# A change to a kernel

A Trainium2 kernel in raw Bass. Each change is traced through the code before it is run; then its result is given, and at the end why.

## The inputs

From the reference program:

~~~python
kernel_name = 'mk_perceiver_d4_seqx_r4_d57b8e'
~~~

The reference program's inputs, by name, type and shape:

~~~text
x: float32 [1, 128, 256]
ctx_1024: float32 [1, 12544, 256]
fside_SxS2_0: float32 [128, 12544]
fside_BxS2_0: float32 [1, 12544]
mask_BxS2_ik0: int32 [1, 12544]
mask_Bx1x1xS2_fk0: float32 [1, 1, 1, 12544]
L0_xattn_q_w: float32 [256, 256]
L0_xattn_q_b: float32 [256]
L0_xattn_k_w: float32 [256, 256]
L0_xattn_k_b: float32 [256]
L0_xattn_v_w: float32 [256, 256]
L0_xattn_v_b: float32 [256]
L0_attn_Wq: float32 [256, 256]
L0_attn_bq: float32 [256]
L0_attn_Wk: float32 [256, 256]
L0_attn_bk: float32 [256]
L0_attn_Wv: float32 [256, 256]
L0_attn_bv: float32 [256]
L0_ffn_Wg: float32 [256, 16]
L0_ffn_bg: float32 [16]
L0_ffn_w1: float32 [16, 256, 256]
L0_ffn_b1: float32 [16, 1]
L0_ffn_w2: float32 [16, 256, 256]
L0_ffn_b2: float32 [16, 1]
L0_ffn_w3: float32 [16, 256, 256]
L0_ffn_b3: float32 [16, 1]
L1_xattn_Wk: float32 [256, 256]
L1_xattn_bk: float32 [256]
L1_xattn_Wv: float32 [256, 256]
L1_xattn_bv: float32 [256]
L1_xattn_Wq: float32 [256, 256]
L1_xattn_bq: float32 [256]
L1_xattn_Wo: float32 [256, 256]
L1_xattn_bo: float32 [256]
L1_attn_Wq: float32 [256, 256]
L1_attn_Wk: float32 [256, 256]
L1_attn_Wv: float32 [256, 256]
L1_attn_Wb: float32 [256, 4]
L1_attn_conv_q_w: float32 [256, 4]
L1_attn_conv_k_w: float32 [256, 4]
L1_attn_conv_v_w: float32 [256, 4]
L1_attn_ms_w3: float32 [256, 3]
L1_attn_ms_w15: float32 [256, 15]
L1_attn_ms_w31: float32 [256, 31]
L1_attn_kernel_mix_w: float32 [192, 64]
L1_attn_channel_mixer_w: float32 [256, 256]
L1_attn_fusion_w1: float32 [268, 512]
L1_attn_fusion_b1: float32 [512]
L1_attn_fusion_w2: float32 [512, 12]
L1_attn_fusion_b2: float32 [12]
L1_attn_o_norm_w: float32 [64]
L1_attn_Wo: float32 [256, 256]
L1_ffn_gate_w: float32 [256, 8]
L1_ffn_w1: float32 [8, 256, 512]
L1_ffn_b1: float32 [8, 512]
L1_ffn_ln1_g: float32 [8, 512]
L1_ffn_ln1_b: float32 [8, 512]
L1_ffn_w2: float32 [8, 512, 256]
L1_ffn_b2: float32 [8, 256]
L1_ffn_ln_g: float32 [256]
L1_ffn_ln_b: float32 [256]
L2_xattn_wq: float32 [256, 256]
L2_xattn_bq: float32 [256]
L2_xattn_wk: float32 [256, 256]
L2_xattn_bk: float32 [256]
L2_xattn_wv: float32 [256, 256]
L2_xattn_bv: float32 [256]
L2_xattn_wo: float32 [256, 256]
L2_xattn_bo: float32 [256]
L2_attn_W: float32 [256, 768]
L2_ffn_w1: float32 [256, 1024]
L2_ffn_b1: float32 [1024]
L2_ffn_w2: float32 [1024, 256]
L2_ffn_b2: float32 [256]
L3_xattn_Wq: float32 [256, 256]
L3_xattn_bq: float32 [256]
L3_xattn_Wk: float32 [256, 256]
L3_xattn_bk: float32 [256]
L3_xattn_Wv: float32 [256, 256]
L3_xattn_bv: float32 [256]
L3_xattn_Wo: float32 [256, 256]
L3_xattn_bo: float32 [256]
L3_attn_ln_w: float32 [256]
L3_attn_ln_b: float32 [256]
L3_attn_w_qkv: float32 [768, 256]
L3_attn_w_out: float32 [256, 256]
L3_ffn_centroids: float32 [8, 256]
L3_ffn_ln_g: float32 [8, 256]
L3_ffn_ln_b: float32 [8, 256]
L3_ffn_w1: float32 [8, 1024, 256]
L3_ffn_b1: float32 [8, 1024]
L3_ffn_w2: float32 [8, 256, 1024]
L3_ffn_b2: float32 [8, 256]
~~~

## The kernel

This version passes the check below. Parts that the changes do not touch are left out, as marked.

~~~python
from contextlib import ExitStack
import numpy as np
import concourse.bass as bass
from concourse import mybir
F32 = mybir.dt.float32
I32 = mybir.dt.int32
F32R = mybir.dt.float32r
ALU = mybir.AluOpType
ACT = mybir.ActivationFunctionType
AX = mybir.AxisListType.X
P = 128
D = 256
DC = D // P
NKEYS = 12544
HX = 16
HD = D // HX
HPC = P // HD
BIG = 1e30
class Module:
    def __init__(self, nc, name):
        self.nc, self.name, self.stack, self.sems = nc, name, ExitStack(), {}
    def sb(self, name, shape, dtype=F32):
        return self.stack.enter_context(self.nc.sbuf_tensor(f"{self.name}_{name}", shape, dtype))
    def ps(self, name, shape=(P, 512), dtype=F32):
        return self.stack.enter_context(self.nc.psum_tensor(f"{self.name}_{name}", list(shape), dtype))
    def sem(self, name):
        if name not in self.sems:
            self.sems[name] = self.nc.alloc_semaphore(f"{self.name}_{name}")
        return self.sems[name]
    def end(self):
        self.nc.clear_and_free_semaphores(list(self.sems.values()))
        self.nc.all_engine_barrier()
        self.stack.close()
KB = 512
NBLK = NKEYS // KB
TAIL = NKEYS - NBLK * KB
S_RING = 4
T_RING = 2
P_RING = 8
PT_RING = 8
PROJECT_STEPS = (2, 4, 10, 14)
PROJ_COPY_STEPS = (3, 5, 12, 15)
OT_COPY_STEP = 6
ADD_STEP = 9
TURN_LAG = 3
COPY_LAG = 2
OUT_STEP = 8
DRAIN = 10
VW = 32
DVE_COPIES = (1,)
def cross_attention(nc, st, name, w, mask_kind):
    m = Module(nc, name)
    sb, ps, sem = m.sb, m.ps, m.sem
    x, ident = st["x"], st["ident"]
    has_wo = "wo" in w
    xn = sb("xn", [P, D])
    stats = sb("stats", [P, 6])
# ... lines 58 to 73 left out
    v = sb("v", [P, 2, KB // P, HX, VW])
    raw = sb("raw", [P, 2, KB], I32 if mask_kind == "int" else F32) if mask_kind else None
    pad = sb("pad", [P, 2, KB]) if mask_kind == "two" else None
    mask = sb("mask", [P, 2, KB]) if mask_kind else None
    block_max = sb("block_max", [P, HX])
    neg_max = sb("neg_max", [P, 2, HX])
    max_step = sb("max_step", [P, HX])
    alpha = sb("alpha", [P, HX])
# ... lines 82 to 91 left out
    HIGH, LOW = 0, 1
    PRODUCTS = ((HIGH, HIGH), (LOW, HIGH), (HIGH, LOW))
    SLOT = 2 * HD
    ROWS = len(PRODUCTS) * SLOT
    STACKED = len(PRODUCTS) * (P // SLOT) * 16
    LAST = NBLK
    keys = lambda b: TAIL if isinstance(b, int) and b == LAST else KB
    def loads(b, odd):
        return b // 2 + 1 if isinstance(b, int) else (b - odd) // 2 + 1
    def in_register(eng, value):
        return value if isinstance(value, int) else eng.to_reg(value)
    def lagging(b, odd, step, lag):
        h = step - lag
        if h >= 0:
            return (b, odd, h) if h < HX else None
        return None if isinstance(b, int) and b == 0 or h < -HX else (b - 1, 1 - odd, h + HX)
    def over_blocks(eng, body, peeled=0):
        body(0, 0)
        body(1, 1)
        with eng.Fori(1, (NBLK - peeled) // 2) as pair:
            body(pair * 2, 0)
            body(pair * 2 + 1, 1)
        for b in range(NBLK - peeled, LAST + 1):
            body(b, b % 2)
    def copied(h):
        return "probT_copied_dve" if h % 4 in DVE_COPIES else "probT_copied_act"
    def copies(b, h):
        mine = [i for i in range(HX) if copied(i) == copied(h)]
        return b * len(mine) + len([i for i in mine if i <= h]) if h >= 0 else \
            b * len(mine) - len([i for i in mine if i - HX > h])
    def copy_turned(e, copy, b, odd, h):
        nk = keys(b)
        e.wait_ge(sem("turned"), b * HX + h + 1)
        if not (isinstance(b, int) and b == 0 and h < PT_RING):
            e.wait_ge(sem("valued"), b * 4 + h // 4 - 1)
        copy(probT[:, h % PT_RING, 0:nk], p_t[h % T_RING][:, 0:nk]).then_inc(sem(copied(h)), 1)
    with nc.Block() as block:
        @block.sync
        def _(e):
# ... lines 131 to 140 left out
            def load(b, odd):
                nk = keys(b)
                late = not (isinstance(b, int) and b < 2)
                if late:
                    e.wait_ge(sem("ctx_split"), b - 1)
                e.dma_start(ctx[:, odd, :, 0:nk], ctx_dram[:, :, bass.ds(b * KB, nk)]).then_inc(sem(f"ctx_loaded_{odd}"), 16)
                if mask_kind:
                    if late:
                        e.wait_ge(sem("mask_made"), b - 1)
                    src = w["mask"]
                    if mask_kind == "two":
                        e.dma_start(raw[:, odd, 0:nk], src[:, bass.ds(b * KB, nk)]).then_inc(sem(f"mask_loaded_{odd}"), 16)
                        e.dma_start(pad[:, odd, 0:nk], w["pad"][:, bass.ds(b * KB, nk)].broadcast_to([P, nk])).then_inc(sem(f"mask_loaded_{odd}"), 16)
                    else:
                        e.dma_start(raw[:, odd, 0:nk], src[:, bass.ds(b * KB, nk)].broadcast_to([P, nk])).then_inc(sem(f"mask_loaded_{odd}"), 16)
            def stack(dst, src, signal):
                for slot, part in enumerate(src):
                    for pair in range(P // SLOT):
                        rows = slice(pair * SLOT, (pair + 1) * SLOT)
                        e.dma_start(dst(slice(slot * SLOT, (slot + 1) * SLOT), pair), part(rows, pair)).then_inc(signal, 16)
            def stack_k(b, odd):
                nk = keys(b)
                split, used = in_register(e, b * 4 + 2), in_register(e, (b - 1) * HX)
                e.wait_ge(sem("proj_copied"), split)
                if not (isinstance(b, int) and b < 2):
                    e.wait_ge(sem("scored"), used)
                stack(lambda slot, pair: k_stack[slot, odd, pair::P // SLOT, 0:nk].bitcast(F32),
                      [lambda rows, pair, kp=kp: kT[rows, odd, kp, :, 0:nk].bitcast(F32) for _, kp in PRODUCTS],
                      sem(f"k_stacked_{odd}"))
            def body(b, odd):
                if not (isinstance(b, int) and b + 2 > LAST):
                    load(b + 2, odd)
                if not (isinstance(b, int) and b == LAST):
                    stack_k(b + 1, 1 - odd)
            load(0, 0)
# ... lines 176 to 184 left out
        def _(e):
# ... lines 186 to 188 left out
            def split_ctx(b, odd):
                nk = keys(b)
                e.wait_ge(sem(f"ctx_loaded_{odd}"), loads(b, odd) * 16)
                if not (isinstance(b, int) and b < 2):
                    used = in_register(e, (b - 1) * 4)
                    e.wait_ge(sem("v_ones"), 1)
                    e.wait_ge(sem("projected"), used)
                high, low = ctx_part[:, odd, HIGH, :, 0:nk], ctx_part[:, odd, LOW, :, 0:nk]
                e.tensor_copy(high, ctx[:, odd, :, 0:nk]).then_inc(sem("ctx_high"), 1)
                e.wait_ge(sem("ctx_high"), b + 1)
                e.tensor_tensor(low, ctx[:, odd, :, 0:nk], high.bitcast(F32), ALU.subtract).then_inc(sem("ctx_split"), 1)
            def make_mask(b, odd):
                nk = keys(b)
                e.wait_ge(sem(f"mask_loaded_{odd}"), loads(b, odd) * (32 if mask_kind == "two" else 16))
                if not (isinstance(b, int) and b < 2):
                    used = in_register(e, (b - 1) * HX)
                    e.wait_ge(sem("v_ones"), 1)
                    e.wait_ge(sem("maxed"), used)
                r, q = raw[:, odd, 0:nk], mask[:, odd, 0:nk]
                if mask_kind == "int":
                    i = e.tensor_scalar(q, r, 0.0, -BIG, ALU.is_gt, ALU.mult)
                elif mask_kind == "float":
                    i = e.tensor_scalar(q, r, -1e9, None, ALU.mult)
                else:
                    i = e.tensor_tensor(q, r, pad[:, odd, 0:nk], ALU.add)
                i.then_inc(sem("mask_made"), 1)
            def body(b, odd):
                if not (isinstance(b, int) and b == LAST):
                    split_ctx(b + 1, 1 - odd)
                if mask_kind:
                    make_mask(b, odd)
            split_ctx(0, 0)
            over_blocks(e, body)
        @block.tensor
        def _(e):
            e.wait_ge(sem("normed"), 1)
            for c in range(DC):
                i = e.transpose(p_t[0][:, c * P:(c + 1) * P], xn[:, c * P:(c + 1) * P], ident[:])
            i.then_inc(sem("xn_turned"), 1)
            def project(b, odd, part):
                nk = keys(b)
                if part == 0:
                    e.wait_ge(sem("ctx_split"), b + 1)
                if not (isinstance(b, int) and b == 0 and part == 0):
                    e.wait_ge(sem("proj_copied"), b * 4 + part)
                if part == 2 and not (isinstance(b, int) and b < 2):
                    e.wait_ge(sem("added"), b - 1)
                steps = [(a, c, c == 0 and a == PRODUCTS[0], c == DC - 1 and a == PRODUCTS[-1])
                         for a in PRODUCTS for c in range(DC)]
                if part < 2:
                    for (wp, cp), c, start, stop in steps:
                        i = e.matmul(p_proj[:, 0:nk], wk_part[:, wp, c, part * P:(part + 1) * P],
                                     ctx_part[:, odd, cp, c, 0:nk], start=start, stop=stop)
                if part >= 2:
                    for t in range(2):
                        k0 = ((part - 2) * 2 + t) * P
                        if k0 < nk:
                            for (wp, cp), c, start, stop in steps:
                                i = e.matmul(p_proj[:, t * D:(t + 1) * D], ctx_part[:, odd, cp, c, k0:k0 + P],
                                             wv_part[:, wp, c, :], start=start, stop=stop)
                i.then_inc(sem("projected"), 1)
            def scores(b, odd, h):
                nk = keys(b)
                if not (isinstance(b, int) and b == 0 and h < S_RING):
                    e.wait_ge(sem("exped"), b * HX + h - S_RING + 1)
                e.matmul(p_s[h % S_RING][:, 0:nk], q_stack[0:ROWS, h, :], k_stack[0:ROWS, odd, h // 2, 0:nk],
                         start=True, stop=True).then_inc(sem("scored"), 1)
            def turn(b, odd, h):
                nk = keys(b)
                e.wait_ge(sem("exped"), b * HX + h + 1)
                if not (isinstance(b, int) and b == 0 and h < T_RING):
                    e.wait_ge(sem(copied(h - T_RING)), copies(b, h - T_RING))
                for t in range(nk // P):
                    i = e.transpose(p_t[h % T_RING][:, t * P:(t + 1) * P], prob[:, h % P_RING, t * P:(t + 1) * P], ident[:])
                i.then_inc(sem("turned"), 1)
            def values(b, odd, g):
                nk = keys(b)
                if g == 0:
                    e.wait_ge(sem("proj_copied"), (b + 1) * 4)
                if g == 0 and not (isinstance(b, int) and b == 0):
                    e.wait_ge(sem("oT_copied"), b)
                for s in range(4):
                    if s in (max(DVE_COPIES), 3):
                        e.wait_ge(sem(copied(4 * g + s)), copies(b, 4 * g + s))
                for t in range(nk // P):
                    for s in range(4):
                        h = 4 * g + s
                        i = e.matmul(p_oT[VW * s:VW * s + VW, g * P:(g + 1) * P], v[:, odd, t, h, :],
                                     probT[:, h % PT_RING, t * P:(t + 1) * P], start=t == 0, stop=t == nk // P - 1)
                i.then_inc(sem("valued"), 1)
            def turn_out(b, projected):
                e.wait_ge(sem("oT_copied"), b + 1)
                e.wait_ge(sem("proj_copied"), projected)
                if not (isinstance(b, int) and b == 0):
                    e.wait_ge(sem("added"), b)
                for g in range(4):
                    i = e.transpose(p_proj[:, g * P:(g + 1) * P], oT[:, g, :], ident[:])
                i.then_inc(sem("o_turned"), 1)
            def behind(b, odd, step):
                at = lagging(b, odd, step, TURN_LAG)
                if at:
                    turn(*at)
                if step % 4 == 1:
                    at = lagging(b, odd, step, 9)
                    if at:
                        values(at[0], at[1], at[2] // 4)
                if step % HX == OUT_STEP:
                    at = lagging(b, odd, step, HX + OUT_STEP)
                    if at:
                        turn_out(at[0], 4 * NBLK + 4 if step > HX or isinstance(b, int) and b == LAST else 4 * b + 6)
            def body(b, odd):
                last = isinstance(b, int) and b == LAST
                for h in range(HX):
                    if h == 0:
                        e.wait_ge(sem(f"k_stacked_{odd}"), loads(b, odd) * STACKED)
                    scores(b, odd, h)
                    behind(b, odd, h)
                    if h in PROJECT_STEPS and not last:
                        project(b + 1, 1 - odd, PROJECT_STEPS.index(h))
            e.wait_ge(sem("q_weights"), 32)
            e.wait_ge(sem("xnT_copied"), 1)
            for oc in range(DC):
                for c in range(DC):
                    i = e.matmul(p_t[1][:, oc * P:(oc + 1) * P], wq[:, c, oc * P:(oc + 1) * P], xnT[:, c, :],
                                 start=c == 0, stop=c == DC - 1)
            i.then_inc(sem("q_made"), 1)
            e.wait_ge(sem("kv_split"), 2)
            for part in range(4):
                project(0, 0, part)
            e.wait_ge(sem("q_stacked"), STACKED)
            over_blocks(e, body)
            for step in range(HX, HX + DRAIN):
                behind(LAST, LAST % 2, step)
            if has_wo:
                e.wait_ge(sem("o_final"), 1)
# ... lines 324 to 332 left out
        def _(e):
            e.wait_ge(sem("stats"), 2)
            e.activation(rstd[:, 0:1], rstd[:, 1:2], ACT.Sqrt).then_inc(sem("root"), 1)
            def copy_proj(b, odd, part):
                nk = keys(b)
                e.wait_ge(sem("projected"), b * 4 + part + 1)
                if part < 2:
                    e.activation(kT[:, odd, HIGH, part, 0:nk], p_proj[:, 0:nk], ACT.Identity,
                                 bias=bias_k[:, part:part + 1]).then_inc(sem("k_high"), 1)
                    return
                else:
                    t0 = (part - 2) * 2
                    nt = min(2, max(nk // P - t0, 0))
                    if nt:
                        i = e.activation(v[:, odd, t0:t0 + nt, :, 0:HD],
                                         p_proj[:, 0:nt * D].rearrange("p (t h d) -> p t h d", t=nt, h=HX), ACT.Copy)
                    else:
                        i = e.nop()
                i.then_inc(sem("proj_copied"), 1)
            def body(b, odd):
                first, last = isinstance(b, int) and b == 0, isinstance(b, int) and b == LAST
                nk = keys(b)
                for h in range(HX):
                    e.wait_ge(sem("maxed"), b * HX + h + 1)
                    if not (first and h < P_RING):
                        e.wait_ge(sem("turned"), b * HX + h - P_RING + 1)
                    e.activation(prob[:, h % P_RING, 0:nk], p_s[h % S_RING][:, 0:nk], ACT.Exp,
                                 bias=neg_max[:, odd, h:h + 1]).then_inc(sem("exped"), 1)
                    if h in PROJ_COPY_STEPS and not last:
                        copy_proj(b + 1, 1 - odd, PROJ_COPY_STEPS.index(h))
                    behind(b, odd, h)
            def behind(b, odd, step):
                if step % HX == 2:
                    at = lagging(b, odd, step, HX + 2)
                    if at:
                        rise(at[0])
                at = lagging(b, odd, step, COPY_LAG)
                if at and at[2] % 4 not in DVE_COPIES:
                    copy_turned(e, e.copy, *at)
            def rise(b):
                e.wait_ge(sem("stepped"), b + 1)
                if not (isinstance(b, int) and b == 0):
                    e.wait_ge(sem("scaled"), b)
                e.activation(alpha[:], max_step[:], ACT.Exp).then_inc(sem("alpha"), 1)
# ... lines 377 to 382 left out
            over_blocks(e, body)
            for step in range(HX, HX + DRAIN):
                behind(LAST, LAST % 2, step)
        @block.vector
        def _(e):
            e.bn_stats(stats[:], x[:]).then_inc(sem("bn"), 1)
            e.memset(acc[:], 0.0).then_inc(sem("acc_zero"), 1)
            e.memset(neg_max[:], BIG).then_inc(sem("acc_zero"), 1)
            e.wait_ge(sem("bn"), 1)
            e.bn_aggr(mean_var[:], stats[:]).then_inc(sem("stats"), 1)
# ... lines 393 to 399 left out
            e.tensor_copy(xnT[:].rearrange("p c n -> p (c n)"), p_t[0][:, 0:D]).then_inc(sem("xnT_copied"), 1)
            def k_low(b, odd, part):
                nk = keys(b)
                e.wait_ge(sem("k_high"), b * 2 + part + 1)
                e.scalar_tensor_tensor(kT[:, odd, LOW, part, 0:nk], p_proj[:, 0:nk], bias_k[:, part:part + 1],
                                       kT[:, odd, HIGH, part, 0:nk].bitcast(F32), ALU.add,
                                       ALU.subtract).then_inc(sem("proj_copied"), 1)
# ... lines 407 to 424 left out
            for part in range(2):
                k_low(0, 0, part)
            e.wait_ge(sem("acc_zero"), 2)
            def body(b, odd):
                first, last = isinstance(b, int) and b == 0, isinstance(b, int) and b == LAST
                nk = keys(b)
                if mask_kind:
                    e.wait_ge(sem("mask_made"), b + 1)
                for h in range(HX):
                    made = in_register(e, b * HX + h + 1)
                    if mask_kind:
                        e.wait_ge(sem("acc_zero"), 2)
                    e.wait_ge(sem("scored"), made)
                    s = p_s[h % S_RING][:, 0:nk]
                    if mask_kind:
                        e.tensor_tensor_reduce(s, s, mask[:, odd, 0:nk], 1.0, -3e38, ALU.add, ALU.max,
                                               block_max[:, h:h + 1]).then_inc(sem("head_maxed"), 1)
                    else:
                        e.tensor_reduce(block_max[:, h:h + 1], s, AX, ALU.max).then_inc(sem("head_maxed"), 1)
                    e.wait_ge(sem("head_maxed"), b * HX + h + 1)
                    e.scalar_tensor_tensor(neg_max[:, odd, h:h + 1], block_max[:, h:h + 1], -1.0,
                                           neg_max[:, 1 - odd, h:h + 1], ALU.mult, ALU.min).then_inc(sem("maxed"), 1)
                    if h in PROJ_COPY_STEPS[0:2] and not last:
                        k_low(b + 1, 1 - odd, PROJ_COPY_STEPS.index(h))
                    behind(b, odd, h)
                if not first:
                    e.wait_ge(sem("alpha"), b)
                e.wait_ge(sem("maxed"), (b + 1) * HX)
                e.tensor_tensor(max_step[:], neg_max[:, odd, :], neg_max[:, 1 - odd, :], ALU.subtract).then_inc(sem("stepped"), 1)
            def behind(b, odd, step):
                if step % HX == OT_COPY_STEP:
                    at = lagging(b, odd, step, HX + OT_COPY_STEP)
                    if at:
                        copy_oT(at[0])
                if step % HX == ADD_STEP:
                    at = lagging(b, odd, step, HX + ADD_STEP)
                    if at:
                        accumulate(at[0])
                at = lagging(b, odd, step, COPY_LAG)
                if at and at[2] % 4 in DVE_COPIES:
                    copy_turned(e, e.tensor_copy, *at)
            def copy_oT(b):
                e.wait_ge(sem("valued"), (b + 1) * 4)
                if not (isinstance(b, int) and b == 0):
                    e.wait_ge(sem("o_turned"), b)
                e.tensor_copy(oT[:].rearrange("p g n -> p (g n)"), p_oT[:]).then_inc(sem("oT_copied"), 1)
            def accumulate(b):
                e.wait_ge(sem("alpha"), b + 1)
                if not (isinstance(b, int) and b == 0):
                    e.wait_ge(sem("added"), b)
                a = acc[:, :, 0:HD + 1]
                e.tensor_tensor(a, a, alpha[:].unsqueeze(2).broadcast_to([P, HX, HD + 1]), ALU.mult).then_inc(sem("scaled"), 1)
                e.wait_ge(sem("scaled"), b + 1)
                e.wait_ge(sem("o_turned"), b + 1)
                e.tensor_tensor(a, a, p_proj[:].rearrange("p (h d) -> p h d", h=HX)[:, :, 0:HD + 1], ALU.add).then_inc(sem("added"), 1)
            over_blocks(e, body)
            for step in range(HX, HX + DRAIN):
                behind(LAST, LAST % 2, step)
            e.wait_ge(sem("added"), LAST + 1)
            e.reciprocal(rsum[:], acc[:, :, HD]).then_inc(sem("rsum"), 1)
# ... lines 485 to 501 left out
def chain(e, sem):
    count = [0]
    def link(i):
        count[0] += 1
        i.then_inc(sem, 1)
        e.wait_ge(sem, count[0])
    return link
def norm_scratch(m, tag):
    return m.sb(f"{tag}_stats", [P, 6]), m.sb(f"{tag}_mean_var", [P, 2]), m.sb(f"{tag}_rstd", [P, 2])
def norm_vector(e, m, link, tag, scratch, src, out, eps=1e-5):
    stats, mean_var, rstd = scratch
    link(e.bn_stats(stats[:], src))
    link(e.bn_aggr(mean_var[:], stats[:]))
    e.tensor_scalar(rstd[:, 1:2], mean_var[:, 1:2], eps, None, ALU.add).then_inc(m.sem(f"{tag}_var"), 1)
    e.wait_ge(m.sem(f"{tag}_root"), 1)
    link(e.reciprocal(rstd[:, 1:2], rstd[:, 0:1]))
    e.tensor_scalar(out, src, mean_var[:, 0:1], rstd[:, 1:2], ALU.subtract, ALU.mult).then_inc(m.sem(f"{tag}_normed"), 1)
def norm_scalar(e, m, tag, scratch):
    rstd = scratch[2]
    e.wait_ge(m.sem(f"{tag}_var"), 1)
    e.activation(rstd[:, 0:1], rstd[:, 1:2], ACT.Sqrt).then_inc(m.sem(f"{tag}_root"), 1)
def turn_chunks(e, ident, bank, src, chunks=DC):
    for c in range(chunks):
        i = e.transpose(bank[:, c * P:(c + 1) * P], src[:, c * P:(c + 1) * P], ident[:])
    return i
def project_turned(e, bank, w, xT, chunks_out=DC, at=0):
    for oc in range(chunks_out):
        for c in range(DC):
            i = e.matmul(bank[:, at + oc * P:at + (oc + 1) * P], w[:, c, oc * P:(oc + 1) * P], xT[:, c, :],
                         start=c == 0, stop=c == DC - 1)
    return i
def project_rows(e, out, xT, w, chunks=DC):
    for c in range(chunks):
        i = e.matmul(out, xT[:, c, :], w[:, c, :], start=c == 0, stop=c == chunks - 1)
    return i
def chunked(w):
    return w.rearrange("(c p) n -> p c n", p=P)
def one_head_attention(nc, st, name, w, kind):
    m = Module(nc, name)
    sb, ps, sem = m.sb, m.ps, m.sem
# ... lines 542 to 557 left out
    with nc.Block() as block:
        @block.sync
        def _(e):
            for t, src in loads:
                e.dma_start(t[:], src).then_inc(sem("weights"), 16)
# ... lines 563 to 588 left out
        def _(e):
# ... lines 590 to 596 left out
            i.then_inc(sem("k_copied"), 1)
            if not columns:
                e.wait_ge(sem("v_made"), 1)
                e.copy(v[:], p_v[:, 0:D]).then_inc(sem("v_copied"), 1)
# ... lines 601 to 603 left out
        def _(e):
# ... lines 605 to 621 left out
            else:
                link(e.tensor_tensor(s[:], p_s[:, 0:P], mask[:], ALU.mult))
                link(e.tensor_scalar(zero[:], s[:], 0.0, -9e15, ALU.is_equal, ALU.mult))
                link(e.tensor_tensor(s[:], s[:], zero[:], ALU.add))
            link(e.tensor_reduce(top[:], s[:], AX, ALU.max))
            e.tensor_scalar(low[:], top[:], -1.0, None, ALU.mult).then_inc(sem("low"), 1)
            e.wait_ge(sem("exped"), 1)
# ... lines 629 to 639 left out
def token_choice_experts(nc, st, name, w):
    m = Module(nc, name)
    sb, ps, sem = m.sb, m.ps, m.sem
    x, ident = st["x"], st["ident"]
    E, K, RING = 16, 64, 4
# ... lines 645 to 656 left out
    with nc.Block() as block:
        @block.sync
        def _(e):
            for t, src in ((wg, chunked(w["wg"])), (bg, w["bg"]), (b12, w["b12"]), (b3, w["b3"])):
                e.dma_start(t[:], src).then_inc(sem("gate_weights"), 16)
            for x_ in range(E):
                if x_ >= RING:
                    e.wait_ge(sem("y_made"), x_ - RING + 1)
                for t, src in ((w1, w["w1"]), (w2, w["w2"]), (w3, w["w3"])):
                    e.dma_start(t[:, x_ % RING, :, :], chunked(src[x_])).then_inc(sem(f"expert_loaded_{x_ % RING}"), 16)
# ... lines 667 to 721 left out
        def _(e):
# ... lines 723 to 728 left out
            link(e.tensor_scalar(logits[:], p_g[0:E, 0:P], bg[:, 0:1], None, ALU.add))
            link(e.tensor_reduce(top[:], logits[:], AX, ALU.max))
            e.tensor_scalar(low[:], top[:], -1.0, None, ALU.mult).then_inc(sem("low"), 1)
            e.wait_ge(sem("exped"), 1)
            link(e.reciprocal(inv[:], total[:]))
            link(e.tensor_scalar(prob[:], prob[:], inv[:, 0:1], None, ALU.mult))
            for k in range(K // 8):
                src = prob if k == 0 else left
                link(e.max(best[:], src[:]))
                link(e.match_replace(left[:], best[:], src[:], -1.0))
            link(e.tensor_scalar(left[:], left[:], 0.0, None, ALU.is_lt))
# ... lines 740 to 750 left out
def top_two_experts(nc, st, name, w):
    m = Module(nc, name)
    sb, ps, sem = m.sb, m.ps, m.sem
    x, ident = st["x"], st["ident"]
    E, H = 8, 512
    HC = H // P
# ... lines 757 to 776 left out
    with nc.Block() as block:
        @block.sync
        def _(e):
            small = ((gate, chunked(w["gate"])), (b1, w["b1"]), (g1, w["g1"]), (b1n, w["b1n"]), (b2, w["b2"]),
                     (out_g, w["out_g"]), (out_b, w["out_b"]))
            for t, src in small:
                e.dma_start(t[:], src).then_inc(sem("small_weights"), 16)
            for x_ in range(E):
                e.dma_start(w1[:, x_], chunked(w["w1"][x_])).then_inc(sem(f"w1_loaded_{x_}"), 16)
            for x_ in range(E):
                e.dma_start(w2[:, x_], chunked(w["w2"][x_])).then_inc(sem(f"w2_loaded_{x_}"), 16)
        @block.gpsimd
        def _(e):
            e.memset(ones[:], 1.0).then_inc(sem("constants"), 1)
            for k in range(E):
                e.memset(gates[:, E + k:E + k + 1], -1.0 - k).then_inc(sem("constants"), 1)
            for k in range(8):
                e.memset(wanted[:, k:k + 1], -1.0 - k).then_inc(sem("constants"), 1)
# ... lines 795 to 814 left out
            def second(x_):
                e.wait_ge(sem("activated"), x_ + 1)
                e.wait_ge(sem(f"w2_loaded_{x_}"), 16)
                if x_ >= 2:
                    e.wait_ge(sem("y_added"), x_ - 1)
                project_rows(e, p_y[x_ % 2][:, 0:D], a[:, x_ % 2], w2[:, x_], HC).then_inc(sem("y_made"), 1)
# ... lines 821 to 849 left out
        def _(e):
# ... lines 851 to 855 left out
            link(e.tensor_copy(logits[:], p_g[:, 0:E]))
            link(e.tensor_reduce(low[:], logits[:], AX, ALU.max))
            e.tensor_scalar(low[:], low[:], -1.0, None, ALU.mult).then_inc(sem("low"), 1)
            e.wait_ge(sem("exped"), 1)
# ... lines 860 to 900 left out
TAPS = (3, 15, 31)
LEAD = max(TAPS) - 1
def delta_rule_attention(nc, st, name, w):
    m = Module(nc, name)
    sb, ps, sem = m.sb, m.ps, m.sem
    x, ident = st["x"], st["ident"]
    NH, HW = 4, 64
    LEVELS = 7
    H2 = 2 * D
    HC = H2 // P
    G = 3 * NH
# ... lines 912 to 935 left out
    AT, BT = sb("AT", [P, NH, P]), sb("BT", [P, NH, P])
    X, XT, Y = sb("X", [P, NH, P]), sb("XT", [P, NH, P]), sb("Y", [P, NH, P])
# ... lines 938 to 946 left out
    o, part, oss, oinv = sb("o", [P, NH, HW]), sb("part", [P, NH, HW]), sb("oss", [P, NH]), sb("oinv", [P, 2, NH])
# ... lines 948 to 956 left out
    ALL = 16 * len(loads)
    def half(h):
        return slice(HW * (h % 2), HW * (h % 2) + HW), h // 2
    with nc.Block() as block:
        @block.sync
        def _(e):
            for t, src in loads:
                e.dma_start(t, src).then_inc(sem("weights"), 16)
        @block.gpsimd
        def _(e):
            e.memset(pre[:, :, :, 0:3], 0.0).then_inc(sem("pads"), 1)
            e.memset(vpad[:, :, 0:LEAD], 0.0).then_inc(sem("pads"), 1)
# ... lines 969 to 1068 left out
        def _(e):
# ... lines 1070 to 1074 left out
            for i in range(3):
# ... lines 1076 to 1087 left out
                e.wait_ge(sem("convolved_part"), 2 * (i + 1))
                e.nop().then_inc(sem("convolved"), 1)
            for i in range(3):
                e.wait_ge(sem("sigmoids"), i + 1)
# ... lines 1092 to 1102 left out
            link(e.tensor_copy(branch[:, 2].rearrange("p a b -> p (a b)"), bank[5][:, 0:D]))
            e.nop().then_inc(sem("branch_copied"), 1)
            e.wait_ge(sem("roots"), 1)
            link(e.reciprocal(scl[:], root[:]))
            n8 = nat[:, 0:2].rearrange("p i h d -> p (i h) d")
            link(e.tensor_tensor(n8, n8, scl[:].unsqueeze(2).broadcast_to([P, 2 * NH, HW]), ALU.mult))
            e.nop().then_inc(sem("rows_ready"), 1)
            e.wait_ge(sem("beta_done"), 1)
            over = beta[:].unsqueeze(2).broadcast_to([P, NH, HW])
            e.tensor_tensor(kb[:], nat[:, 1], over, ALU.mult).then_inc(sem("rows_ready"), 1)
            link(e.tensor_tensor(vb[:], branch[:, 2], over, ALU.mult))
            e.nop().then_inc(sem("rows_ready"), 1)
            for n, (dst, out) in enumerate(((AT, 2), (locT, 6))):
                e.wait_ge(sem("products"), n + 1)
# ... lines 1117 to 1126 left out
            for level in range(LEVELS):
                link(e.tensor_tensor(BT[:], AT[:], below[:, level, :].unsqueeze(1).broadcast_to([P, NH, P]), ALU.mult))
                e.nop().then_inc(sem("B_masked"), 1)
                e.wait_ge(sem("BX_made"), level + 1)
                e.tensor_copy(flat(Y), bank[4][:]).then_inc(sem("BX_copied"), 1)
# ... lines 1132 to 1134 left out
                link(e.tensor_tensor(flat(XT), flat(XT), bank[0][:], ALU.subtract))
                e.nop().then_inc(sem("X_updated"), 1)
            e.wait_ge(sem("u_made"), 1)
            e.tensor_copy(flat(u), bank[4][:, 0:D]).then_inc(sem("u_copied"), 1)
            for s, (n, t) in enumerate(zip(TAPS, taps)):
                for j in range(n):
# ... lines 1141 to 1146 left out
                    e.wait_ge(sem("ms_taps"), 2 * (sum(TAPS[:s]) + j + 1))
            e.nop().then_inc(sem("ms_made"), 1)
            e.wait_ge(sem("delta_made"), 1)
            link(e.tensor_copy(branch[:, 1].rearrange("p a b -> p (a b)"), bank[5][:, 0:D]))
# ... lines 1151 to 1153 left out
            link(e.tensor_scalar(absmean[:], absmean[:], 1.0 / HW, None, ALU.mult))
            e.nop().then_inc(sem("means_made"), 1)
            e.wait_ge(sem("means_turned"), 1)
            e.tensor_copy(absT[:], bank[6][0:G, 0:P]).then_inc(sem("absT_copied"), 1)
# ... lines 1158 to 1184 left out
STEP = 256.0
MAGIC = 1.5 * 2.0 ** 23
def rounded_ffn(nc, st, name, w):
    m = Module(nc, name)
    sb, ps, sem = m.sb, m.ps, m.sem
    x, ident = st["x"], st["ident"]
    F = 1024
    FC = F // P
# ... lines 1193 to 1203 left out
    with nc.Block() as block:
        @block.sync
        def _(e):
            for t, src in ((w1, chunked(w["w1"])), (w2, chunked(w["w2"])), (b1, w["b1"]), (b2, w["b2"])):
                e.dma_start(t[:], src).then_inc(sem("weights"), 16)
        @block.gpsimd
        def _(e):
            e.memset(ones[:], 1.0).then_inc(sem("ones"), 1)
# ... lines 1212 to 1229 left out
        def _(e):
            norm_scalar(e, m, "ln", scratch)
            for k in range(2):
                e.wait_ge(sem("piece_ends"), k + 1)
                e.activation(y[:, k, :], left[:, k, :], ACT.Gelu).then_inc(sem("gelus"), 1)
        @block.vector
        def _(e):
# ... lines 1237 to 1240 left out
            def rounded(dst, src):
                link(e.tensor_scalar(dst, src, STEP, MAGIC, ALU.mult, ALU.add))
                link(e.tensor_scalar(dst, dst, MAGIC, 1.0 / STEP, ALU.subtract, ALU.mult))
# ... lines 1244 to 1260 left out
            rounded(hT[:].rearrange("p c n -> p (c n)"), c[:])
            e.nop().then_inc(sem("h_done"), 1)
            e.wait_ge(sem("out_made"), 1)
            rounded(out[:], p_o[:, 0:D])
            e.tensor_tensor(x[:], x[:], out[:], ALU.add)
    m.end()
def window_attention(nc, st, name, w):
    m = Module(nc, name)
    sb, ps, sem = m.sb, m.ps, m.sem
    x, ident = st["x"], st["ident"]
    NH, HW = 4, 64
# ... lines 1272 to 1289 left out
    with nc.Block() as block:
        @block.sync
        def _(e):
            for t, src in loads:
                e.dma_start(t[:], src).then_inc(sem("weights"), 16)
        @block.tensor
        def _(e):
# ... lines 1297 to 1315 left out
            for h in range(NH):
                i = e.matmul(p_o[:, h * HW:(h + 1) * HW], probT[:, h, :], v[:, h * HW:(h + 1) * HW], start=True, stop=True)
            i.then_inc(sem("valued"), 1)
            e.wait_ge(sem("o_done"), 1)
            turn_chunks(e, ident, p_t, o[:].rearrange("p h d -> p (h d)")).then_inc(sem("o_turned"), 1)
# ... lines 1321 to 1323 left out
        def _(e):
            norm_scalar(e, m, "ln", scratch)
            norm_scalar(e, m, "ln2", scratch2)
            e.wait_ge(sem("v_made"), 1)
            e.copy(v[:], p_v[:, 0:D]).then_inc(sem("v_copied"), 1)
            e.wait_ge(sem("low"), 1)
            for h in range(NH):
                e.activation(prob[:, h, :], s[:, h, :], ACT.Exp, bias=low[:, h:h + 1],
                             accum_out=total[:, h:h + 1]).then_inc(sem("exped"), 1)
        @block.vector
        def _(e):
# ... lines 1335 to 1347 left out
            H = HW // 2
# ... lines 1349 to 1363 left out
            link(e.reciprocal(inv[:], total[:]))
            e.wait_ge(sem("valued"), 1)
            e.tensor_tensor(o[:], p_o[:, 0:D].rearrange("p (h d) -> p h d", h=NH),
                            inv[:].unsqueeze(2).broadcast_to([P, NH, HW]), ALU.mult).then_inc(sem("o_done"), 1)
# ... lines 1368 to 1373 left out
def nearest_expert(nc, st, name, w):
    m = Module(nc, name)
    sb, ps, sem = m.sb, m.ps, m.sem
    x, ident = st["x"], st["ident"]
    E, F, RING = 8, 1024, 4
    FC = F // P
# ... lines 1380 to 1396 left out
        def _(e):
            for t, src in small:
                e.dma_start(t[:], src).then_inc(sem("small_weights"), 16)
            for x_ in range(E):
                if x_ >= RING:
                    e.wait_ge(sem("y_made"), x_ - RING + 1)
                e.dma_start(w1[:, x_ % RING], chunked(w["w1"][x_])).then_inc(sem(f"expert_loaded_{x_ % RING}"), 16)
                e.dma_start(w2[:, x_ % RING], chunked(w["w2"][x_])).then_inc(sem(f"expert_loaded_{x_ % RING}"), 16)
# ... lines 1405 to 1413 left out
            def first(x_):
                e.wait_ge(sem(f"expert_loaded_{x_ % RING}"), 32 * (x_ // RING + 1))
                e.wait_ge(sem("xe_made"), x_ + 1)
                if x_ >= 2:
                    e.wait_ge(sem("h_low"), x_ - 1)
                    e.wait_ge(sem("h_high"), x_ - 1)
                project_turned(e, p_h[x_ % 2], w1[:, x_ % RING], xe[:, x_ % 2], FC).then_inc(sem("h_made"), 1)
            def second(x_):
                e.wait_ge(sem("h_low"), x_ + 1)
                e.wait_ge(sem("h_high"), x_ + 1)
                if x_ >= 2:
                    e.wait_ge(sem("y_added"), x_ - 1)
                project_rows(e, p_y[x_ % 2][:, 0:D], h[:, x_ % 2], w2[:, x_ % RING], FC).then_inc(sem("y_made"), 1)
# ... lines 1427 to 1437 left out
        def _(e):
            for k in range(E):
                e.memset(aff[:, E + k:E + k + 1], -3.0e38 - k * 1e36).then_inc(sem("fillers"), 1)
            for k in range(8):
                e.memset(wanted[:, k:k + 1], -3.0e38 - k * 1e36).then_inc(sem("fillers"), 1)
# ... lines 1443 to 1466 left out
            def affine(x_):
                if x_ >= 2:
                    e.wait_ge(sem("h_made"), x_ - 1)
                for c in range(DC):
                    i = e.tensor_scalar(xe[:, x_ % 2, c, :], xhT[:, c, :], g[:, x_, c:c + 1], b[:, x_, c:c + 1],
                                        ALU.mult, ALU.add)
                i.then_inc(sem("xe_made"), 1)
            def add_y(x_):
                e.wait_ge(sem("y_made"), x_ + 1)
                if x_:
                    e.wait_ge(sem("y_added"), x_)
                e.scalar_tensor_tensor(x[:], p_y[x_ % 2][:, 0:D], weight[:, x_:x_ + 1], x[:],
                                       ALU.mult, ALU.add).then_inc(sem("y_added"), 1)
# ... lines 1480 to 1516 left out
        def _(e):
            e.dma_start(st["x"][:], a["x"]).then_inc(m.sem("loaded"), 16)
            e.dma_start(st["ident"][:], a["c_ident"]).then_inc(m.sem("loaded"), 16)
            e.dma_start(st["head_rows"][:], a["c_head_rows"]).then_inc(m.sem("loaded"), 16)
            e.wait_ge(m.sem("loaded"), 48)
    def L0_xattn():
        cross_attention(nc, st, "L0x", {"ctxT": a["ctxT"], "mask": a["mask_BxS2_ik0"], "wq": a["L0_xattn_q_w"],
                        "bq": a["L0_xattn_q_b"], "wk": a["L0_xattn_k_w"], "bk": a["L0_xattn_k_b"],
                        "wv": a["L0_xattn_v_w"], "bv": a["L0_xattn_v_b"]}, "int")
    def L1_xattn():
        cross_attention(nc, st, "L1x", {"ctxT": a["ctxT"], "mask": a["fside_SxS2_0"], "pad": a["fside_BxS2_0"],
                        "wq": a["L1_xattn_Wq"], "bq": a["L1_xattn_bq"], "wk": a["L1_xattn_Wk"],
                        "bk": a["L1_xattn_bk"], "wv": a["L1_xattn_Wv"], "bv": a["L1_xattn_bv"],
                        "wo": a["L1_xattn_Wo"], "bo": a["L1_xattn_bo"]}, "two")
    def L2_xattn():
        cross_attention(nc, st, "L2x", {"ctxT": a["ctxT"], "wq": a["L2_xattn_wq"], "bq": a["L2_xattn_bq"],
                        "wk": a["L2_xattn_wk"], "bk": a["L2_xattn_bk"], "wv": a["L2_xattn_wv"],
                        "bv": a["L2_xattn_bv"], "wo": a["L2_xattn_wo"], "bo": a["L2_xattn_bo"]}, None)
    def L3_xattn():
        cross_attention(nc, st, "L3x", {"ctxT": a["ctxT"], "mask": a["mask_Bx1x1xS2_fk0"], "wq": a["L3_xattn_Wq"],
                        "bq": a["L3_xattn_bq"], "wk": a["L3_xattn_Wk"], "bk": a["L3_xattn_bk"],
                        "wv": a["L3_xattn_Wv"], "bv": a["L3_xattn_bv"], "wo": a["L3_xattn_Wo"],
                        "bo": a["L3_xattn_bo"]}, "float")
    def L0_attn():
        one_head_attention(nc, st, "L0a", {"wq": a["L0_attn_Wq"], "bq": a["L0_attn_bq"], "wk": a["L0_attn_Wk"],
                           "bk": a["L0_attn_bk"], "wv": a["L0_attn_Wv"], "bv": a["L0_attn_bv"],
                           "mask": a["c_after"]}, "columns")
    def L2_attn():
        qkv = [a["L2_attn_W"][:, i * D:(i + 1) * D] for i in range(3)]
        one_head_attention(nc, st, "L2a", {"wq": qkv[0], "wk": qkv[1], "wv": qkv[2], "mask": a["c_upper"]}, "upper")
    def L0_ffn():
        token_choice_experts(nc, st, "L0f", {"wg": a["L0_ffn_Wg"], "bg": a["L0_ffn_bg"], "b12": a["L0_ffn_b12"],
                             "b3": a["L0_ffn_b3"], "w1": a["L0_ffn_w1"], "w2": a["L0_ffn_w2"], "w3": a["L0_ffn_w3"]})
    def L1_attn():
        w = {n: a[f"L1_attn_{n}"] for n in ("Wq", "Wk", "Wv", "Wb", "Wo", "short", "ms3", "ms15", "ms31", "mix")}
        w.update(mixer=a["L1_attn_channel_mixer_w"], fw1=a["L1_attn_fusion_w1"], fb1=a["L1_attn_fusion_b1"],
                 fw2=a["L1_attn_fusion_w2"], fb2=a["L1_attn_fusion_b2"], onorm=a["L1_attn_o_norm_w"],
                 below=a["c_below"], causalT=a["c_upper"])
        delta_rule_attention(nc, st, "L1a", w)
    def L1_ffn():
        top_two_experts(nc, st, "L1f", {"gate": a["L1_ffn_gate_w"], "w1": a["L1_ffn_w1"], "b1": a["L1_ffn_b1"],
                        "g1": a["L1_ffn_ln1_g"], "b1n": a["L1_ffn_ln1_b"], "w2": a["L1_ffn_w2"],
                        "b2": a["L1_ffn_b2"], "out_g": a["L1_ffn_ln_g"], "out_b": a["L1_ffn_ln_b"]})
    def L2_ffn():
        rounded_ffn(nc, st, "L2f", {n: a[f"L2_ffn_{n}"] for n in ("w1", "b1", "w2", "b2")})
    def L3_attn():
        window_attention(nc, st, "L3a", {"ln_w": a["L3_attn_ln_w"], "ln_b": a["L3_attn_ln_b"],
                         "wqkv": a["L3_attn_w_qkv"], "wo": a["L3_attn_w_out"], "cos": a["c_cos"],
                         "sin": a["c_sin"], "mask": a["c_window"]})
    def L3_ffn():
        nearest_expert(nc, st, "L3f", {"cent": a["L3_ffn_centroids"], "g": a["L3_ffn_ln_g"], "b": a["L3_ffn_ln_b"],
                       "w1": a["L3_ffn_w1"], "b1": a["L3_ffn_b1"], "w2": a["L3_ffn_w2"], "b2": a["L3_ffn_b2"]})
# ... lines 1569 to 1576 left out
        def _(e):
            e.dma_start(a["out"], st["x"][:]).then_inc(m.sem("stored"), 16)
            e.wait_ge(m.sem("stored"), 16)
    m.end()
def lay_out(inputs):
# ... lines 1582 to 1584 left out
    T = lambda v: np.ascontiguousarray(np.swapaxes(v, -1, -2))
# ... lines 1586 to 1642 left out
def kernel(**inputs):
    import concourse.bacc as bacc
    from concourse.bass_utils import run_bass_kernel_spmd
    nc = bacc.Bacc("TRN2", target_bir_lowering=False, num_devices=1)
    arrays = lay_out(inputs)
    a = {n: nc.dram_tensor(f"in_{n}", list(v.shape), mybir.dt.from_np(v.dtype), kind="ExternalInput").ap()
         for n, v in arrays.items()}
    a["out"] = nc.dram_tensor("out_x", [P, D], F32, kind="ExternalOutput").ap()
    build(nc, a)
    r = run_bass_kernel_spmd(nc, [{f"in_{n}": v for n, v in arrays.items()}], core_ids=[0])
    return r.results[0]["out_x"].reshape(1, P, D)
~~~

## The check

Each version is built for the chip and then run in the instruction-level simulator with its race detector on. The run must end, and the outputs must be finite and agree with the reference within bounds. A version can fail by a data race, a semaphore race, a deadlock, NaN or inf, wrong values, a read of memory that it has not written, or a refusal by the build. The simulator fills memory that was never written with NaN and refuses most reads of bytes that still belong to an earlier tile.

## Change 1, to the kernel above

~~~diff
--- before.py
+++ after.py
@@ -38,8 +38,9 @@
 T_RING = 2
 P_RING = 8
 PT_RING = 8
-PROJECT_STEPS = (2, 4, 10, 14)
-PROJ_COPY_STEPS = (3, 5, 12, 15)
+PROJECT_STEPS = {0: ((0, 1),), 3: ((1, 1),), 10: ((2, 0),), 11: ((2, 1),), 13: ((3, 0),), 14: ((3, 1),)}
+PROJ_COPY_STEPS = (1, 4, 12, 15)
+K_LOW_STEPS = (1, 5)
 OT_COPY_STEP = 6
 ADD_STEP = 9
 TURN_LAG = 3
@@ -201,7 +202,7 @@
                 nk = keys(b)
                 e.wait_ge(sem(f"mask_loaded_{odd}"), loads(b, odd) * (32 if mask_kind == "two" else 16))
                 if not (isinstance(b, int) and b < 2):
-                    used = in_register(e, (b - 1) * HX)
+                    used = in_register(e, (b - 1) * (HX // 2))
                     e.wait_ge(sem("v_ones"), 1)
                     e.wait_ge(sem("maxed"), used)
                 r, q = raw[:, odd, 0:nk], mask[:, odd, 0:nk]
@@ -225,13 +226,14 @@
             for c in range(DC):
                 i = e.transpose(p_t[0][:, c * P:(c + 1) * P], xn[:, c * P:(c + 1) * P], ident[:])
             i.then_inc(sem("xn_turned"), 1)
-            def project(b, odd, part):
+            def project(b, odd, part, half=None):
                 nk = keys(b)
+                halves = (0, 1) if half is None or part < 2 else (half,)
                 if part == 0:
                     e.wait_ge(sem("ctx_split"), b + 1)
-                if not (isinstance(b, int) and b == 0 and part == 0):
+                if 0 in halves and not (isinstance(b, int) and b == 0 and part == 0):
                     e.wait_ge(sem("proj_copied"), b * 4 + part)
-                if part == 2 and not (isinstance(b, int) and b < 2):
+                if part == 2 and 0 in halves and not (isinstance(b, int) and b < 2):
                     e.wait_ge(sem("added"), b - 1)
                 steps = [(a, c, c == 0 and a == PRODUCTS[0], c == DC - 1 and a == PRODUCTS[-1])
                          for a in PRODUCTS for c in range(DC)]
@@ -240,13 +242,18 @@
                         i = e.matmul(p_proj[:, 0:nk], wk_part[:, wp, c, part * P:(part + 1) * P],
                                      ctx_part[:, odd, cp, c, 0:nk], start=start, stop=stop)
                 if part >= 2:
-                    for t in range(2):
+                    i = None
+                    for t in halves:
                         k0 = ((part - 2) * 2 + t) * P
                         if k0 < nk:
                             for (wp, cp), c, start, stop in steps:
                                 i = e.matmul(p_proj[:, t * D:(t + 1) * D], ctx_part[:, odd, cp, c, k0:k0 + P],
                                              wv_part[:, wp, c, :], start=start, stop=stop)
-                i.then_inc(sem("projected"), 1)
+                if 1 in halves:
+                    if i is None:
+                        e.nop().then_inc(sem("projected"), 1)
+                    else:
+                        i.then_inc(sem("projected"), 1)
             def scores(b, odd, h):
                 nk = keys(b)
                 if not (isinstance(b, int) and b == 0 and h < S_RING):
@@ -261,21 +268,25 @@
                 for t in range(nk // P):
                     i = e.transpose(p_t[h % T_RING][:, t * P:(t + 1) * P], prob[:, h % P_RING, t * P:(t + 1) * P], ident[:])
                 i.then_inc(sem("turned"), 1)
-            def values(b, odd, g):
+            def values(b, odd, g, half):
                 nk = keys(b)
-                if g == 0:
+                nt = nk // P // 2
+                if half == 1:
+                    pass
+                elif g == 0:
                     e.wait_ge(sem("proj_copied"), (b + 1) * 4)
-                if g == 0 and not (isinstance(b, int) and b == 0):
+                if half == 0 and g == 0 and not (isinstance(b, int) and b == 0):
                     e.wait_ge(sem("oT_copied"), b)
                 for s in range(4):
-                    if s in (max(DVE_COPIES), 3):
+                    if half == 0 and s in (max(DVE_COPIES), 3):
                         e.wait_ge(sem(copied(4 * g + s)), copies(b, 4 * g + s))
-                for t in range(nk // P):
+                for t in range(half * nt, half * nt + nt):
                     for s in range(4):
                         h = 4 * g + s
                         i = e.matmul(p_oT[VW * s:VW * s + VW, g * P:(g + 1) * P], v[:, odd, t, h, :],
                                      probT[:, h % PT_RING, t * P:(t + 1) * P], start=t == 0, stop=t == nk // P - 1)
-                i.then_inc(sem("valued"), 1)
+                if half == 1:
+                    i.then_inc(sem("valued"), 1)
             def turn_out(b, projected):
                 e.wait_ge(sem("oT_copied"), b + 1)
                 e.wait_ge(sem("proj_copied"), projected)
@@ -288,10 +299,10 @@
                 at = lagging(b, odd, step, TURN_LAG)
                 if at:
                     turn(*at)
-                if step % 4 == 1:
-                    at = lagging(b, odd, step, 9)
+                if step % 4 in (1, 2):
+                    at = lagging(b, odd, step, 8 + step % 4)
                     if at:
-                        values(at[0], at[1], at[2] // 4)
+                        values(at[0], at[1], at[2] // 4, step % 4 - 1)
                 if step % HX == OUT_STEP:
                     at = lagging(b, odd, step, HX + OUT_STEP)
                     if at:
@@ -303,8 +314,8 @@
                         e.wait_ge(sem(f"k_stacked_{odd}"), loads(b, odd) * STACKED)
                     scores(b, odd, h)
                     behind(b, odd, h)
-                    if h in PROJECT_STEPS and not last:
-                        project(b + 1, 1 - odd, PROJECT_STEPS.index(h))
+                    for part, half in PROJECT_STEPS.get(h, ()) if not last else ():
+                        project(b + 1, 1 - odd, part, half)
             e.wait_ge(sem("q_weights"), 32)
             e.wait_ge(sem("xnT_copied"), 1)
             for oc in range(DC):
@@ -353,7 +364,7 @@
                 first, last = isinstance(b, int) and b == 0, isinstance(b, int) and b == LAST
                 nk = keys(b)
                 for h in range(HX):
-                    e.wait_ge(sem("maxed"), b * HX + h + 1)
+                    e.wait_ge(sem("maxed"), b * (HX // 2) + h // 2 + 1)
                     if not (first and h < P_RING):
                         e.wait_ge(sem("turned"), b * HX + h - P_RING + 1)
                     e.activation(prob[:, h % P_RING, 0:nk], p_s[h % S_RING][:, 0:nk], ACT.Exp,
@@ -441,15 +452,17 @@
                                                block_max[:, h:h + 1]).then_inc(sem("head_maxed"), 1)
                     else:
                         e.tensor_reduce(block_max[:, h:h + 1], s, AX, ALU.max).then_inc(sem("head_maxed"), 1)
-                    e.wait_ge(sem("head_maxed"), b * HX + h + 1)
-                    e.scalar_tensor_tensor(neg_max[:, odd, h:h + 1], block_max[:, h:h + 1], -1.0,
-                                           neg_max[:, 1 - odd, h:h + 1], ALU.mult, ALU.min).then_inc(sem("maxed"), 1)
-                    if h in PROJ_COPY_STEPS[0:2] and not last:
-                        k_low(b + 1, 1 - odd, PROJ_COPY_STEPS.index(h))
+                    if h % 2:
+                        two = slice(h - 1, h + 1)
+                        e.wait_ge(sem("head_maxed"), b * HX + h + 1)
+                        e.scalar_tensor_tensor(neg_max[:, odd, two], block_max[:, two], -1.0,
+                                               neg_max[:, 1 - odd, two], ALU.mult, ALU.min).then_inc(sem("maxed"), 1)
+                    if h in K_LOW_STEPS and not last:
+                        k_low(b + 1, 1 - odd, K_LOW_STEPS.index(h))
                     behind(b, odd, h)
                 if not first:
                     e.wait_ge(sem("alpha"), b)
-                e.wait_ge(sem("maxed"), (b + 1) * HX)
+                e.wait_ge(sem("maxed"), (b + 1) * (HX // 2))
                 e.tensor_tensor(max_step[:], neg_max[:, odd, :], neg_max[:, 1 - odd, :], ALU.subtract).then_inc(sem("stepped"), 1)
             def behind(b, odd, step):
                 if step % HX == OT_COPY_STEP:
~~~

### Trace

1. The hunks in order.
   - Constants: `PROJECT_STEPS` becomes a dict of (part, half), copy steps become 1, 4, 12, 15, and `K_LOW_STEPS = (1, 5)` is new.
   - `make_mask`: the `maxed` target is halved.
   - `project`: parts 2 and 3 may run in halves of `p_proj`. `projected` fires with half 1, with a nop branch.
   - `values`: split in two halves over t. `valued` fires in half 1.
   - PE `behind`: values run at steps 1 and 2 mod 4. PE `body`: iterates the dict.
   - ACT `body`: the `maxed` target becomes `b * (HX // 2) + h // 2 + 1`.
   - DVE `body`: `neg_max` is updated two heads at a time at odd h, `k_low` moves, and the end wait is halved.

2. Sizes and trips. NBLK = 24 and TAIL = 256. With `peeled=0`, `over_blocks` runs 0 and 1 as ints, 2..23 in `Fori`, then int 24. `project(b + 1)` for block 24 is therefore reached from symbolic b = 23, so `keys` returns 512. Does the nop branch ever fire? Part 3 would have k0 = 256 and 384, both below 512, so `i` is always a matmul. The sequencer-only nop, which would not mark completion, is never emitted. The same fact explains why the old code never met an unbound `i`.

3. Counts of `maxed`. One increment per odd h gives 8 per block. For h = 0 and 1 of block 0, ACT waits for 1; for h = 14 and 15 it waits for 8. For block 5, h = 6, it waits for 44, the fourth pair. The DVE end wait is (b+1)*8. `make_mask` waits (b-1)*8, which is all of blocks 0..b-2, and so covers the earlier users of `mask[:, odd]`. All printed waiters in `cross_attention` were converted. Lines 58-73, 131-140, 176-184, 186-188 and 377-382 are left out and cannot be inspected for another waiter.

4. Does the pair update read settled data? `e.wait_ge(sem("head_maxed"), b * HX + h + 1)` at odd h covers both columns of `block_max[:, two]`. The other input, `neg_max[:, 1 - odd, two]`, was completed by the previous block's `maxed` wait at its end. In block 0 it is the BIG memset, behind `acc_zero` 2. Operands are [P, 2] fp32 in SBUF with an immediate scalar, a form the old [P, 1] call already shared. Old readers of `neg_max[:, odd]` are exps of b-2. `scored` for block b follows `exped` in the PE chain, so those reads have ended.

5. Is `p_s` safe with a delayed `maxed`? In the masked variants DVE rewrites `s`, and exp(h) waits for a `maxed` whose writer waited for both `head_maxed`. Scores h waits for exp h-4. With four slots, scores 0..3 can run before any exp of the current block. Of the scores, pair (0,1) needs only scored 1, so there is no cycle at the start. Scores(4) needs exp 0, which needs pair (0,1). Closed.

6. Project halves and PSUM. Half 0 writes columns 0:256 and half 1 writes 256:512 of one 2 KiB bank. The Trainium skill's PSUM page says `first_mm` clears bits of the whole bank and keeps data. Half 0's accumulation is complete before half 1 starts, so its sums stay. ACT reads only after `projected`, which rides the last matmul of half 1; matmuls complete in program order. Between steps 10 and 11 no other `p_proj` writer exists, since `turn_out` is at step 8. Half 0 of part 2 waits for `proj_copied` (B+1)*4+2 and, for project index 2 or more, `added` B. Part 3 half 0 waits for (B+1)*4+3. For parts 0 and 1, `halves` is (0, 1) even though half is 1, so their waits remain.

7. Does part 0 at step 0 of block B deadlock? It waits for `proj_copied` (B+1)*4, from ACT step 15 of B-1. That needs exp 15, hence pair (14,15), hence scored 15, already issued; and `projected` from PE step 14. DVE step 15's copy of head 13 follows `maxed`, and its turn is in PE step 0 before the project. The `ctx_split` B+2 needs load(B+1), issued in sync body B-1 or the prologue, and `projected` B*4, already met. No cycle there.

8. Steps 1 to 5 of a middle block. ACT step 0 ends with the copy of old head 14, whose turn is in PE step 1. ACT step 1 does exp 1, then k_high part 0. DVE step 1 posts the pair (0,1) before `k_low`, so ACT can reach it. PE step 3 waits for k_low 0. ACT step 4 needs pair (4,5), posted by DVE step 5 before `k_low` part 1; that pair needs scored 5, which needs exp 1. DVE step 3's copy of head 1 needs PE step 4's turn, which needs exp 1. Thus k_low 1 waits only for work that can proceed. Had it preceded `maxed`, it would stall; it does not.

9. Steps 6 to 15. DVE step 6 needs `valued` 4B from PE step 6, whose turn(3) needs exp 3 and DVE copy 1. PE step 8 `turn_out` needs `oT_copied` and `proj_copied` 4B+6: 4(B+1) plus the two k_lows, since `b` in that expression is the current block. DVE step 9 then needs scored 9 and `o_turned`, and PE step 10 needs `added`. ACT step 12 needs pair (12,13): scored 13 comes at the start of PE step 13, before `project` (3,0) waits for that copy. DVE step 11 waits for PE step 12's turn(9), itself before that. ACT step 15 follows PE step 14. No cycle.

10. Does the values split break accumulation? Steps 1 and 2 give h = -8, so head 8 of the previous block, g = 2, halves 0 and 1. Steps 5/6 give g = 3, 9/10 g = 0, 13/14 g = 1. No other g or writer of `p_oT` falls between halves, so start at t = 0 and no start in half 1 accumulate within one group. For TAIL, nt = 1: half 0 takes t = 0, half 1 takes t = 1 with stop. Drain steps 17/18 and 21/22 finish g = 2 and 3 of block 24. `lagging` in block 0 at steps 1, 2, 5, 6 returns None.

11. Ring reuse after the split. `valued` still rises once per g, in half 1, after all reads of probT. Copy h = 8 waits 4b+1, given at PE step 10; turn(8) is PE step 11, so ACT step 10 can proceed. Copy 12 waits 4b+2, given at step 14. `copy_oT` waits (b+1)*4. `v[:, odd]` is rewritten at ACT step 12 after `added`, later than values half 1 at step 6. Half 1 has no copied wait, but half 0 on the same queue waited for heads 1 and 3 of the group; ACT's counter for head 3 covers 0 and 2.

12. kT reuse one or two steps earlier: the write for B+1 at ACT step 1 overwrites B-1's kT. It follows `projected` from PE, which passed `k_stacked` for B-1 at that block's h = 0. The stacking DMAs had therefore landed. The drain meets `turn_out` with 4*24+4 = 100, and 25 blocks give 100.

13. No fault is found. The riskiest new access is part 1's `k_low` under paired maxima, closed by `maxed` being incremented before `k_low` at h = 5. Next is the halved `values`, closed by `start=t == 0` with adjacent halves. The remaining doubt is the unseen lines. The forecast is a pass.

Verdict before the run: it passes the check (chance of passing: 91 in 100).

### Result

The version passed the check.

## Why change 1 passed

A near version deadlocked:

~~~text
DeadlockException: Deadlock detected!
simulate(): machine quiescent with 14 timeline(s) still parked — deadlock:
  Core 0: DVE waits for ACT, ACT waits for DVE.
  The program has branches, so an instruction said to be still to come may never run.
  Core 0: DVE is stuck at I-2452 (TensorScalarPtr, kernel.py:414): L0x_k_high (Sem137) is 3 and must be >= 4. ACT I-1753 (Activation, kernel.py:350) would add 1, but comes 1 instruction after I-1751, where ACT is stuck; 6 more instructions would add to i
~~~

From that version to this one:

~~~diff
--- before.py
+++ after.py
@@ -41,4 +41,5 @@
 PROJECT_STEPS = {0: ((0, 1),), 3: ((1, 1),), 10: ((2, 0),), 11: ((2, 1),), 13: ((3, 0),), 14: ((3, 1),)}
 PROJ_COPY_STEPS = (1, 4, 12, 15)
+K_LOW_STEPS = (1, 5)
 OT_COPY_STEP = 6
 ADD_STEP = 9
@@ -457,6 +458,6 @@
                         e.scalar_tensor_tensor(neg_max[:, odd, two], block_max[:, two], -1.0,
                                                neg_max[:, 1 - odd, two], ALU.mult, ALU.min).then_inc(sem("maxed"), 1)
-                    if h in PROJ_COPY_STEPS[0:2] and not last:
-                        k_low(b + 1, 1 - odd, PROJ_COPY_STEPS.index(h))
+                    if h in K_LOW_STEPS and not last:
+                        k_low(b + 1, 1 - odd, K_LOW_STEPS.index(h))
                     behind(b, odd, h)
                 if not first:
~~~

The place most easily broken is `k_low` for part 1. `maxed` now rises only at odd h, so `exp` of head 4 waits for pair (4, 5), posted by DVE at h = 5. ACT's second K copy sits at step 4, after that `exp`, and `k_low` waits for its `k_high`.

The rule comes from the code: each engine's stream here is followed in order, so DVE must post the pair before waiting for work that ACT does after it. `K_LOW_STEPS = (1, 5)` does this: at h = 5 the `maxed` increment is written above `k_low`.

The near version took `PROJ_COPY_STEPS[0:2]`, that is (1, 4). At h = 4 no pair is posted, so DVE waits for `k_high` while ACT waits for DVE. The message says `L0x_k_high` is 3 and must be >= 4. From `b * 2 + part + 1`, 4 is b = 1, part 1: the call made in body 0 at h = 4. ACT's I-1753 would supply it, behind I-1751, where ACT is stuck. I-1751 is likely the `exp` of head 4; the visible text does not name its wait.

At h = 1 both versions are safe, because 1 is odd and pair (0, 1) is posted first.

On a chip. No chip run of this version is shown, and a pass in the simulator leaves that open.

The trace in hindsight. Step 8 decided it: it found pair (4, 5) "posted by DVE step 5 before `k_low` part 1" and said that the reverse order would stall, which is what the near version's run shows.

Step 4 is false in "Old readers of `neg_max[:, odd]` are exps of b-2". DVE also reads that half in block b-1, in the pair updates as `neg_max[:, 1 - odd, two]` and in the `max_step` subtract. DVE waits for `head_maxed` before the pair update, and that increment is on a DVE instruction later than those reads, so the outcome stands.

Step 3 left open another `maxed` waiter in left-out lines; the pass shows none that breaks this check.

To carry over. When increments are merged so that one fires per pair, check every wait placed between the two members: the waiting engine must not need work that its partner does only after that later increment.
